# Dense GpSimd copies of the strided Q/K class operands for the coarse QK stage, with scratch buffers re-homed and gathers moved to the sync queue

A Trainium2 kernel in raw Bass for eight cores, reviewed for correctness before it was run.

## The reference

~~~python
import numpy as np
import jax
import jax.numpy as jnp
def _softmax(x, axis=-1):
    return jax.nn.softmax(x, axis=axis)
def _gelu(x):
    return jax.nn.gelu(x, approximate=True)
def _silu(x):
    return jax.nn.silu(x)
def _sigmoid(x):
    return jax.nn.sigmoid(x)
def _layernorm(x, axis=-1, eps=1e-5):
    m = jnp.mean(x, axis=axis, keepdims=True)
    v = jnp.var(x, axis=axis, keepdims=True)
    return (x - m) / jnp.sqrt(v + eps)
def _scatter_add(tgt, idx, src, axis=0):
    return tgt.at[idx].add(src)
def _segment_sum(src, seg, n):
    return jax.ops.segment_sum(src, seg, n)
kernel_name = 'mk_sandwich_d1_jaxref_1024_6fd208'
def setup_inputs(seed: int = 0):
    np.random.seed(seed)
    _w = jnp.asarray
    def _L0_attn_setup():
        import jax, jax.numpy as jnp
        import numpy as np
        _DENSE_LOCAL_W = 32
        _DYADIC = [48, 64, 96, 128, 192, 256, 384, 512, 768, 1024, 1536]
        OFFSETS = sorted(set(range(_DENSE_LOCAL_W + 1)) | set(_DYADIC))
        B, N, D, H = (2, 4096, 1024, 16)
        HD = D // H
        NEG = -1e+30
        def _shift(t, o):
            if o == 0:
                return t
            n = t.shape[2]
            return jnp.pad(t, ((0, 0), (0, 0), (o, 0), (0, 0)))[:, :, :n]
        key = jax.random.key(seed)
        ks = jax.random.split(key, 9)
        alphas = jnp.linspace(0.2, 2.0, H)
        delta = jnp.log1p(jnp.asarray(OFFSETS, dtype=jnp.float32))
        pos_bias = -delta[:, None] * alphas[None, :]
        return {'x': jax.random.normal(ks[0], (B, N, D), jnp.float32), 'qkv_w': jax.random.normal(ks[1], (3 * D, D), jnp.float32) * 0.02, 'qkv_b': jax.random.normal(ks[2], (3 * D,), jnp.float32) * 0.01, 'out_w': jax.random.normal(ks[3], (D, D), jnp.float32) * 0.02, 'out_b': jnp.zeros((D,), jnp.float32), 'gate_w': jax.random.normal(ks[4], (D, D), jnp.float32) * 0.02, 'gate_b': jnp.zeros((D,), jnp.float32), 'pos_bias': pos_bias, 'scale_embed': jax.random.normal(ks[5], (len(OFFSETS), HD), jnp.float32) * 0.02, 'if_gain': 1.0 + jax.random.normal(ks[6], (H,), jnp.float32) * 0.05}
    _L0_attn_in = _L0_attn_setup()
    def _L0_ffn_setup():
        import jax, jax.numpy as jnp
        import numpy as np
        OUT_FEATURES = 512
        IN_FEATURES = 512
        def _unfold_tt(G1, G2):
            W = jnp.einsum('abcd,cefg->abefdg', G1, G2)
            return W.reshape(OUT_FEATURES, IN_FEATURES)
        key = jax.random.key(seed)
        ks = jax.random.split(key, 5)
        std = np.sqrt(2.0 / IN_FEATURES).astype(np.float32)
        x = jax.random.normal(ks[0], (8, 4096, 2 * IN_FEATURES), dtype=jnp.float32)
        G1_R = jax.random.uniform(ks[1], (1, 32, 4, 32), jnp.float32, -std, std)
        G2_R = jax.random.uniform(ks[2], (4, 16, 1, 16), jnp.float32, -std, std)
        G1_I = jax.random.uniform(ks[3], (1, 32, 4, 32), jnp.float32, -std, std)
        G2_I = jax.random.uniform(ks[4], (4, 16, 1, 16), jnp.float32, -std, std)
        bias_real = jnp.zeros((OUT_FEATURES,), jnp.float32)
        bias_imag = jnp.zeros((OUT_FEATURES,), jnp.float32)
        return {'x': x, 'G1_R': G1_R, 'G2_R': G2_R, 'G1_I': G1_I, 'G2_I': G2_I, 'bias_real': bias_real, 'bias_imag': bias_imag}
    _L0_ffn_in = _L0_ffn_setup()
    _d = {
        "L0_attn_x": _L0_attn_in["x"],
        "L0_attn_qkv_w": _L0_attn_in["qkv_w"],
        "L0_attn_qkv_b": _L0_attn_in["qkv_b"],
        "L0_attn_out_w": _L0_attn_in["out_w"],
        "L0_attn_out_b": _L0_attn_in["out_b"],
        "L0_attn_gate_w": _L0_attn_in["gate_w"],
        "L0_attn_gate_b": _L0_attn_in["gate_b"],
        "L0_attn_pos_bias": _L0_attn_in["pos_bias"],
        "L0_attn_scale_embed": _L0_attn_in["scale_embed"],
        "L0_attn_if_gain": _L0_attn_in["if_gain"],
        "L0_ffn_G1_R": _L0_ffn_in["G1_R"],
        "L0_ffn_G2_R": _L0_ffn_in["G2_R"],
        "L0_ffn_G1_I": _L0_ffn_in["G1_I"],
        "L0_ffn_G2_I": _L0_ffn_in["G2_I"],
        "L0_ffn_bias_real": _L0_ffn_in["bias_real"],
        "L0_ffn_bias_imag": _L0_ffn_in["bias_imag"],
    }
    _x0 = _d["L0_attn_x"]
    _d["L0_attn_x"] = jax.random.normal(jax.random.fold_in(jax.random.key(seed), 1), (2, 8192, 1024), dtype=_x0.dtype)
    del _x0
    return _d
def reference(L0_attn_x, L0_attn_qkv_w, L0_attn_qkv_b, L0_attn_out_w, L0_attn_out_b, L0_attn_gate_w, L0_attn_gate_b, L0_attn_pos_bias, L0_attn_scale_embed, L0_attn_if_gain, L0_ffn_G1_R, L0_ffn_G2_R, L0_ffn_G1_I, L0_ffn_G2_I, L0_ffn_bias_real, L0_ffn_bias_imag):
    def _L0_attn_ref(x, qkv_w, qkv_b, out_w, out_b, gate_w, gate_b, pos_bias, scale_embed, if_gain):
        import jax, jax.numpy as jnp
        import numpy as np
        _DENSE_LOCAL_W = 32
        _DYADIC = [48, 64, 96, 128, 192, 256, 384, 512, 768, 1024, 1536]
        OFFSETS = sorted(set(range(_DENSE_LOCAL_W + 1)) | set(_DYADIC))
        B, N, D, H = (2, 4096, 1024, 16)
        HD = D // H
        NEG = -1e+30
        def _shift(t, o):
            if o == 0:
                return t
            n = t.shape[2]
            return jnp.pad(t, ((0, 0), (0, 0), (o, 0), (0, 0)))[:, :, :n]
        b, n, d = x.shape
        qkv = x @ qkv_w.T + qkv_b
        q, k, v = jnp.split(qkv, 3, axis=-1)
        heads = lambda t: t.reshape(b, n, H, HD).transpose(0, 2, 1, 3)
        q, k, v = (heads(q), heads(k), heads(v))
        inv = 1.0 / jnp.sqrt(jnp.asarray(HD, x.dtype))
        qs = jnp.einsum('bhnd,od->bhno', q, scale_embed)
        pos = jnp.arange(n)
        logits = []
        for i, o in enumerate(OFFSETS):
            qk = jnp.einsum('bhnd,bhnd->bhn', q, _shift(k, o))
            lg = qk * inv * (1.0 + qs[..., i]) + pos_bias[i][None, :, None]
            lg = jnp.where(pos[None, None, :] >= o, lg, NEG)
            logits.append(lg)
        logits = jnp.stack(logits, axis=-1)
        p = jax.nn.softmax(logits, axis=-1)
        out = jnp.zeros_like(q)
        for i, o in enumerate(OFFSETS):
            out = out + p[..., i][..., None] * _shift(v, o)
        out = out * if_gain[None, :, None, None]
        out_flat = out.transpose(0, 2, 1, 3).reshape(b, n, d)
        gate = jax.nn.sigmoid(x @ gate_w.T + gate_b)
        return out_flat * gate @ out_w.T + out_b
    def _L0_ffn_ref(x, G1_R, G2_R, G1_I, G2_I, bias_real, bias_imag):
        import jax, jax.numpy as jnp
        import numpy as np
        OUT_FEATURES = 512
        IN_FEATURES = 512
        def _unfold_tt(G1, G2):
            W = jnp.einsum('abcd,cefg->abefdg', G1, G2)
            return W.reshape(OUT_FEATURES, IN_FEATURES)
        W_real = _unfold_tt(G1_R, G2_R)
        W_imag = _unfold_tt(G1_I, G2_I)
        x_real, x_imag = jnp.split(x, 2, axis=-1)
        out_real = x_real @ W_real.T - x_imag @ W_imag.T + bias_real
        out_imag = x_real @ W_imag.T + x_imag @ W_real.T + bias_imag
        return jnp.concatenate([out_real, out_imag], axis=-1)
    x = L0_attn_x
    x = x + _layernorm(_L0_attn_ref(_layernorm(x, axis=-1), L0_attn_qkv_w, L0_attn_qkv_b, L0_attn_out_w, L0_attn_out_b, L0_attn_gate_w, L0_attn_gate_b, L0_attn_pos_bias, L0_attn_scale_embed, L0_attn_if_gain), axis=-1)
    x = x + _layernorm(_L0_ffn_ref(_layernorm(x, axis=-1), L0_ffn_G1_R, L0_ffn_G2_R, L0_ffn_G1_I, L0_ffn_G2_I, L0_ffn_bias_real, L0_ffn_bias_imag), axis=-1)
    return x
~~~

## The kernel before

This version passed the check below.

Parts that the change does not touch are left out, as marked.

~~~python
import contextlib
from collections import defaultdict
import numpy as np
import concourse.bass as bass
import concourse.mybir as mybir
from concourse.bass_utils import run_bass_kernel_spmd
F32 = mybir.dt.float32
F16 = mybir.dt.float16
AF = mybir.ActivationFunctionType
ALU = mybir.AluOpType
AX = mybir.AxisListType
B, N, D, H, HD = 2, 8192, 1024, 16, 64
TOK, HALO, TOT = 2048, 1536, 3584
NG = TOT // 512
NQ = TOK // 128
NU = 16
DENSE = list(range(33))
DYAD = [48, 64, 96, 128, 192, 256, 384, 512, 768, 1024, 1536]
OIDX = {o: i for i, o in enumerate(DENSE + DYAD)}
SLOT_OFF = [32 - s for s in range(33)] + [48] + \
           [256, 192, 128, 64] + [1536, 1024, 512] + [384, 96] + [768]
NS = len(SLOT_OFF)
CGROUPS = [(34, 4, 40, 2), (38, 3, 0, 16), (41, 2, 36, 9), (43, 1, 24, 1)]
LRUN, CRUN = 49, 47
WK = 112
ROW = H * WK
SKEW = ROW + 16
PIMG = 128 * 29696
NEG = -30000.0
CC = 48 + 128 + NS
ENGINES = ("sync", "tensor", "vector", "scalar", "gpsimd")
class Queues:
    def __init__(self):
        self.q = {e: [] for e in ENGINES}
        self.count = defaultdict(int)
    def op(self, eng, fn, *waits, done=True):
        tok = None
        if done:
            self.count[eng] += 1
            tok = (eng, self.count[eng])
        self.q[eng].append((fn, waits, tok, 1))
        return tok
    def dma(self, eng, slot, out, in_, *waits):
        self.count[slot] += 16
        tok = (slot, self.count[slot])
        self.q[eng].append((lambda e: e.dma_start(out=out, in_=in_), waits, tok, 16))
        return tok
    def emit(self, nc, stack):
        sems = {s: stack.enter_context(nc.semaphore("s_" + s)) for s in self.count}
        with nc.Block() as block:
            for eng in ENGINES:
                def body(e, ops=self.q[eng]):
                    seen = {}
                    for fn, waits, tok, amount in ops:
# ... lines 55 to 63 left out
                on_engine(block, eng)(body)
def on_engine(block, eng):
    return {"sync": block.sync, "tensor": block.tensor, "vector": block.vector,
            "scalar": block.scalar, "gpsimd": block.gpsimd}[eng]
def sv(h, off, *dims, p0=0, np_=128):
    pitch = h.shape[1]
    return bass.AP(h, p0 * pitch + off, [[pitch, np_]] + [list(d) for d in dims])
def build_program():
    nc = bass.Bass("TRN2", target_bir_lowering=False)
    t = {}
    def din(name, shape, dtype=F32):
        t[name] = nc.dram_tensor(name, shape, dtype, kind="ExternalInput")
    def dint(name, shape, dtype=F16):
        t[name] = nc.dram_tensor(name, shape, dtype, kind="Internal")
# ... lines 78 to 86 left out
    t["out"] = nc.dram_tensor("out", [TOK, D], F32, kind="ExternalOutput")
# ... lines 88 to 96 left out
    def sb(name, cols, dtype=F16):
        return es.enter_context(nc.sbuf_tensor(name, [128, cols], dtype))
# ... lines 99 to 113 left out
    ps = es.enter_context(nc.psum_tensor("ps", [128, 4096], F32))
# ... lines 115 to 129 left out
    XB = [rx[:, i * 1024:(i + 1) * 1024] for i in range(3)] + [rv.bitcast(F32)[:, 0:1024]]
# ... lines 131 to 141 left out
    def w_load(dst, name, n, *waits):
        c = 8192 // n
        return {i: dma("gpsimd", f"{name}{i}", dst[:, i * c:(i + 1) * c], t[name].ap()[i], *waits) for i in range(n)}
    def w_part(dst, name, i, *waits):
        return dma("gpsimd", f"{name}{i}", dst[:, i * 2048:(i + 1) * 2048], t[name].ap()[i], *waits)
    rqf = rq.bitcast(F32)
    GOFF = [oc * 1024 + 256 for oc in (5, 4)]
# ... lines 149 to 171 left out
    AOFF, TOFF = 7 * 1024 + 256, 6 * 1024 + 256
# ... lines 173 to 202 left out
    def stats(src0, src1, base, *waits, second=None):
        st = [stt_[:, base:base + 6], stt_[:, base + 6:base + 12]]
        op("vector", lambda e: e.bn_stats(st[0], src0), *waits, done=False)
        b1 = op("vector", lambda e: e.bn_stats(st[1], src1), second)
        a = op("vector", lambda e: e.bn_aggr(stt_[:, base + 12:base + 14], stt_[:, base:base + 12]), b1)
# ... lines 208 to 214 left out
    def ln_2(tt, sq):
        x = xr(tt)
        y = rt[:, (tt % 2) * 1024:(tt % 2 + 1) * 1024]
        base = (tt % 2) * 16
        rstd, nmr, mean = (stt_[:, base + k:base + k + 1] for k in (14, 15, 12))
# ... lines 220 to 222 left out
        y1t_tok[tt] = n
        nxt = tt + 8 if tt < 4 else tt + 4
        if nxt >= 8 and not 4 <= tt < 8:
            xfree[nxt] = n
            x_load(nxt)
    def ln_3(tt):
        g = tt // 4
        y = rt[:, (tt % 2) * 1024:(tt % 2 + 1) * 1024]
        for c in range(8):
            tp = op("tensor", lambda e, c=c: e.transpose(ph[:, 3 * 1024 + c * 128:3 * 1024 + (c + 1) * 128],
                                                         y[:, c * 128:(c + 1) * 128], idb[:]),
                    y1t_tok[tt], trfree[0], cc, done=(c == 7))
        y1t_free[tt % 2] = tp
        yt, yo = ysl[g]
# ... lines 237 to 240 left out
    pjn, pjbanks = [0], [3]
    kev, qev = {}, {}
    vst = [None, None]
    vtok = {}
# ... lines 245 to 248 left out
    def fm_chunk(w, wt, g, oc, evict):
        b = pj_bank()
        yt, yo = ysl[g]
        for ic in range(8):
            wof = (oc // 2) * 2048 + ic * 256 + (oc % 2) * 128
            mm = op("tensor", lambda e, ic=ic, wof=wof: e.matmul(
                ps[:, b * 512:(b + 1) * 512], w[:, wof:wof + 128],
                yt[:, yo + ic * 512:yo + (ic + 1) * 512], start=(ic == 0), stop=(ic == 7)),
                wt[oc // 2], bank[b], *(y1tok[4 * g + j] for j in range(4)), done=(ic == 7))
        bank[b] = evict(ps[:, b * 512:(b + 1) * 512], mm)
        return mm
    def k_chunk(g, oc):
        def ev(src, mm):
            kev[g, oc] = op("scalar", lambda e: e.activation(
                rk[:, oc * TOT + g * 512:oc * TOT + (g + 1) * 512], src, AF.Identity, bias=kbc[:, oc:oc + 1]), mm, cc)
            return kev[g, oc]
        return fm_chunk(rw0, wkt, g, oc, ev)
    def q_chunk(g, oc):
        def ev(src, mm):
            qev[g, oc] = op("scalar", lambda e: e.activation(
                rq[:, oc * TOK + (g - 3) * 512:oc * TOK + (g - 2) * 512], src, AF.Identity,
                bias=qbc[:, oc:oc + 1], scale=0.125), mm, cc, *((wst["tok"], *wst["free"]) if g >= 4 and oc >= 4 else ()))
            return qev[g, oc]
        return fm_chunk(rw1, wqt, g, oc, ev)
    def v_chunk(tt, half, eng):
        g, s = tt // 4, tt % 2
        b = pj_bank()
        src = ps[:, b * 512:(b + 1) * 512]
        for ic in range(8):
            yt, yo = ysl[g]
            yo += ic * 512 + (tt % 4) * 128
            mm = op("tensor", lambda e, ic=ic, yo=yo: e.matmul(
                src, yt[:, yo:yo + 128], rw0[:, half * 4096 + ic * 512:half * 4096 + (ic + 1) * 512],
                start=(ic == 0), stop=(ic == 7)), wvt[half], bank[b], y1tok[tt], done=(ic == 7))
        dst = rv[:, s * 1024 + half * 512:s * 1024 + (half + 1) * 512]
        if eng == "scalar":
            bank[b] = op("scalar", lambda e: e.copy(dst, src), mm, vst[s])
        else:
            bank[b] = op("vector", lambda e: e.tensor_copy(dst, src), mm, vst[s])
        vtok[tt, half] = bank[b]
        if half == 1:
            vst[s] = dma("scalar", f"v{s}", bass.AP(t["vimg"], tt * 128 * D, [[D, 128], [1, D]]),
# ... lines 291 to 294 left out
    qkn, rsn = [0], [0]
    rsfree = [None, None]
    sdone, cdone = {}, {}
    rstok = {}
    def qk_pair():
        b = 4 + 2 * (qkn[0] % 2)
        qkn[0] += 1
        return b
    def evict(eng, dst, src, *waits):
        if eng == "scalar":
            return op("scalar", lambda e: e.copy(dst, src), *waits)
        return op(eng, lambda e: e.tensor_copy(dst, src), *waits)
    def s_chunk(b, slot, c8, eng, mm):
        dst = sv(rs, slot * ROW + c8 * 8, [16, WK], [2, 4], [1, 2])
        src = sv(ps, b * 512, [1, WK], [WK, 4], [512, 2])
        bank[b] = bank[b + 1] = evict(eng, dst, src, mm, rsfree[slot])
        return bank[b]
    def local_chunk(qt, c8, eng):
        slot = (rsn[0] // 2) % 2
        rsn[0] += 1
        b = qk_pair()
        g = 3 + qt // 4
        n0 = qt * 128
        for hpl in range(4):
            hp = 4 * c8 + hpl
            for hb in range(2):
                for r in range(2):
                    mm = op("tensor", lambda e, hp=hp, hpl=hpl, hb=hb, r=r: e.matmul(
                        ps[hb * 64:(hb + 1) * 64, (b + r) * 512 + hpl * WK:(b + r) * 512 + (hpl + 1) * WK],
                        rq[r * 64:(r + 1) * 64, hp * TOK + n0 + hb * 64:hp * TOK + n0 + hb * 64 + 64],
                        rk[r * 64:(r + 1) * 64, hp * TOT + HALO + n0 + hb * 64 - 48:
                           hp * TOT + HALO + n0 + hb * 64 + 64],
                        start=True, stop=True, tile_position=(r * 64, hb * 64)),
                        bank[b], bank[b + 1], kev[g, hp], qev[g, hp], done=(hpl == 3 and hb == 1 and r == 1))
        rstok[c8] = s_chunk(b, slot, c8, eng, mm)
        if c8 == 1:
            for hb in range(2):
                rsfree[slot] = dma("sync", f"s{slot}",
                                   bass.AP(t["simg"], (qt * 128 + hb * 64) * SKEW, [[ROW, 64], [1, ROW]]),
                                   rs[hb * 64:(hb + 1) * 64, slot * ROW:(slot + 1) * ROW], rstok[0], rstok[1])
            sdone[qt] = rsfree[slot]
    sq = {}
    for i in range(6):
# ... lines 338 to 340 left out
            cc = constants()
        if 1 <= i < 5:
            ln_2(i - 1, sq[i - 1])
        if i >= 2:
            ln_3(i - 2)
    work = [(k_chunk, g, oc) for g in range(4) for oc in range(8)] + [(q_chunk, 3, oc) for oc in range(8)]
    work += [(k_chunk, 4, oc) for oc in range(8)] + [(q_chunk, 4, oc) for oc in range(4)]
    work += [(k_chunk, 5, oc) for oc in range(8)] + [(q_chunk, 4, oc) for oc in range(4, 8)]
    work += [(q_chunk, 5, oc) for oc in range(8)]
    work += [(c, 6, oc) for c in (k_chunk, q_chunk) for oc in range(8)]
    qk = []
    for n, (chunk, g, oc) in enumerate(work):
        tt = 4 + n // 2
        if n % 2 == 0:
            if n and tt - 1 < NG * 4:
                ln_3(tt - 1)
            if tt < NG * 4:
                ln_2(tt, sq[tt])
        elif tt + 1 < NG * 4:
            sq[tt + 1] = ln_1(tt + 1)
        mm = chunk(g, oc)
        if n % 4 == 3:
            k = n // 4
            if 1 <= k < 5:
                wqt[k - 1] = w_part(rw1, "wq", k - 1, mm, y1t_tok[3 + k])
            if k < 8:
                w_step(k)
            if k >= 6:
                zero_fill(mm)
        if chunk is k_chunk:
            lastk = mm
        elif oc == 7:
            qk += [(qt, c8) for qt in range((g - 3) * 4, (g - 2) * 4) for c8 in range(2)]
        if n % 2 == 1 and qk:
            local_chunk(*qk.pop(0), "vector")
    lastq = mm
    assert not zeros
    vst[0] = vst[1] = y1t_tok[NG * 4 - 1]
    wvt.update(w_load(rw0, "wv", 2, lastk))
    wgt = {}
    LB = [rw1[:, i * 784:(i + 1) * 784] for i in range(2)]
    CB = [rw1[:, 1568 + i * 752:1568 + (i + 1) * 752] for i in range(2)]
    PM = [rw1[:, 3072 + i * 704:3072 + (i + 1) * 704] for i in range(2)]
    PP = [rw1[:, 4480 + i * 704:4480 + (i + 1) * 704] for i in range(2)]
    QS = [rw1[:, 5888 + i * 704:5888 + (i + 1) * 704] for i in range(3)] + \
         [rt[:, i * 704:(i + 1) * 704] for i in range(2)] + [rx.bitcast(F16)[:, 4864:4864 + 704]]
    TB = [rx[:, i * 704:(i + 1) * 704] for i in range(2)]
    TH = [rx[:, 2048 + i * 512:2048 + (i + 1) * 512] for i in range(2)]
    NQS = len(QS)
    qsfree = [lastq] * NQS
    qstok = {}
    s1done, pdone, scat = {}, {}, {}
    gath = {}
    def coarse_qk(u, c8):
        slot = (rsn[0] // 2) % 2
        rsn[0] += 1
        b = qk_pair()
        for hpl in range(4):
            hp = 4 * c8 + hpl
            for k in range(2):
                for r in range(2):
                    mm = op("tensor", lambda e, hp=hp, hpl=hpl, k=k, r=r: e.matmul(
                        ps[k * 64:(k + 1) * 64, (b + r) * 512 + hpl * WK:(b + r) * 512 + (hpl + 1) * WK],
                        sv(rq, hp * TOK + 2 * u + k, [32, 64], p0=r * 64, np_=64),
                        sv(rk, hp * TOT + 2 * u + k, [32, WK], p0=r * 64, np_=64),
                        start=True, stop=True, tile_position=(r * 64, k * 64)),
                        bank[b], bank[b + 1], kev[6, 7], qev[6, 7], done=(hpl == 3 and k == 1 and r == 1))
        rstok[c8] = s_chunk(b, slot, c8, "scalar", mm)
        if c8 == 1:
            rsfree[slot] = dma("scalar", f"s{slot}", bass.AP(t["cimg"], u * 128 * ROW, [[ROW, 128], [1, ROW]]),
                               rs[:, slot * ROW:(slot + 1) * ROW], rstok[0], rstok[1])
            cdone[u] = rsfree[slot]
        return mm
    def coarse_qs(u):
        b = qk_pair()
        for hp in range(8):
            for k in range(2):
                for r in range(2):
                    mm = op("tensor", lambda e, hp=hp, k=k, r=r: e.matmul(
                        ps[k * 64:(k + 1) * 64, (b + r) * 512 + hp * NS:(b + r) * 512 + (hp + 1) * NS],
                        sv(rq, hp * TOK + 2 * u + k, [32, 64], p0=r * 64, np_=64),
                        seb[r * 64:(r + 1) * 64, :], start=True, stop=True, tile_position=(r * 64, k * 64)),
                        bank[b], bank[b + 1], cc, done=(hp == 7 and k == 1 and r == 1))
        s = u % NQS
        dst = sv(QS[s].tensor, QS[s].offset, [NS, 2], [2 * NS, 8], [1, NS])
        src = sv(ps, b * 512, [512, 2], [NS, 8], [1, NS])
        bank[b] = bank[b + 1] = qstok[u] = evict("scalar", dst, src, mm, qsfree[s])
        return mm
    def gather(v):
        s, eng, sm = v % 2, *(("gpsimd", v % 2) if v < NU - 1 else ("sync", 2))
        for k in range(2):
            gl = dma(eng, f"gl{sm}",
                     sv(rw1, s * 784, [1, 16 * LRUN], p0=k * 64, np_=64),
                     bass.AP(t["simg"], (2 * v + k) * SKEW, [[32 * SKEW, 64], [1, 16 * LRUN]]),
                     *(sdone[q] for q in range(NQ)), s1done.get(v - 2), lastq)
        for k in range(2):
            gc = dma(eng, f"gc{sm}",
                     sv(rw1, 1568 + s * 752, [1, 16 * CRUN], p0=k * 64, np_=64),
                     bass.AP(t["cimg"], (2 * v + k) * 64 * ROW, [[SKEW, 64], [1, 16 * CRUN]]),
                     cdone[v], s1done.get(v - 2))
        gp = dma(eng, f"gp{sm}", PM[s], t["pbm"].ap()[v], s1done.get(v - 2), lastq)
        gath[v] = (gl, gc, gp)
    mxd, Zd, rzd = (smx[:, 16 * i:16 * i + 16] for i in range(3))
    expt, dif = {}, {}
    def softmax_a(v):
        s = v % 2
        L, C, T, Q = LB[s], CB[s], TB[s], QS[v % NQS]
        T3 = T.rearrange("p (h s) -> p h s", h=16)
        gl, gc, gp = gath[v]
        def logits(slot0, n, src, first):
            o_ = sv(rx, T.offset + slot0, [NS, 16], [1, n])
            q_ = sv(Q.tensor, Q.offset + slot0, [NS, 16], [1, n])
            return op("vector", lambda e: e.scalar_tensor_tensor(o_, q_, 1.0, src, ALU.add, ALU.mult),
                      *first)
        w = (gl, gc, qstok[v], pdone.get(v - 2))
        logits(0, 33, sv(rw1, L.offset + 16 * 16, [1, 16], [16, 33]), w)
        logits(33, 1, sv(rw1, L.offset, [1, 16], [16, 1]), ())
        for s0, n, p0, st in CGROUPS:
            a = logits(s0, n, sv(rw1, C.offset + p0 * 16, [1, 16], [st * 16, n]), ())
        qsfree[v % NQS] = a
        s1done[v] = op("vector", lambda e: e.tensor_tensor(T, T, PM[s], ALU.add), a, gp)
        m = op("vector", lambda e: e.tensor_reduce(mxd, T3, AX.X, ALU.max), s1done[v])
        mb = sv(smx, 0, [1, 16], [0, NS])
        d = op("vector", lambda e: e.tensor_tensor(T3, T3, mb, ALU.subtract), m)
        dif[v] = d
    def softmax_e(v):
        T = TB[v % 2]
        expt[v] = op("scalar", lambda e: e.activation(T, T, AF.Exp), dif[v])
    def softmax_b(v):
        P_, T = PP[v % 2], TB[v % 2]
        T3 = T.rearrange("p (h s) -> p h s", h=16)
        z = op("vector", lambda e: e.tensor_reduce(Zd, T3, AX.X, ALU.add), expt[v])
        rz = op("vector", lambda e: e.reciprocal(rzd, Zd), z)
        po = P_.rearrange("p (s h) -> p s h", h=16)
        ti = sv(rx, T.offset, [1, NS], [NS, 16])
        rb = sv(smx, 32, [0, NS], [1, 16])
        pdone[v] = op("vector", lambda e: e.tensor_tensor(po, ti, rb, ALU.mult), rz, scat.get(v - 2))
    def scatter(v):
        P_ = PP[v % 2]
        sem = f"sc{v % 2}"
        for k in range(2):
            c = 2 * v + k
            dma("sync", sem, bass.AP(t["plimg"], c * SKEW + 256, [[32 * SKEW, 64], [1, 528]]),
                P_[k * 64:(k + 1) * 64, 0:528], pdone[v], zl[0])
            dma("sync", sem, bass.AP(t["plimg"], c * SKEW, [[32 * SKEW, 64], [1, 16]]),
                P_[k * 64:(k + 1) * 64, 528:544])
        for s0, n, p0, st in CGROUPS:
            scat[v] = dma("sync", sem,
                          bass.AP(t["pcimg"], v * 128 * SKEW + p0 * 16, [[SKEW, 128], [st * 16, n], [1, 16]]),
                          P_[:, s0 * 16:(s0 + n) * 16].rearrange("p (s h) -> p s h", h=16))
    CF = 0
    RB = [(rq, 11776), (rq, 8192), (rq, 9984), (rk, 16384), (rk, 16384 + ROW)]
    PHB = [(rk, 16384 + 2 * ROW), (rq, 13568)]
    def two(h, o):
        return ((h, o), (h, o + 1024))
    VB = [two(rk, 16384 + 3 * ROW + i * 2048) for i in range(3)] + [((rq, 15360), (zt, 0))] + \
         [two(rw1, i * 2048) for i in range(3)]
    PT = [rv, rs]
    prfree, vbfree, ptfree, phfree = [()] * 5, [()] * 7, [None] * 2, {}
    raw, vld, pcp, ptt = {}, {}, {}, {}
    def r_of(U):
        return U % 5 if U < NU else 3 + U % 2
    def ph_of(U):
        return U % 2 if U < NU else 0
    def v_of(U):
        return U % 7 if U < NU else (2, 0, 1)[(U - NU) % 3]
    def raw_load(U, *waits):
        s, kind, idx = r_of(U), "cl"[U // NU], U % NU
        img = t["plimg"] if kind == "l" else t["pcimg"]
        rows, n = (64, ROW) if U < 5 else (32, 1280)
        for p0 in range(0, 128, rows):
            k0 = 512 if p0 % 64 else 0
            raw[U] = dma("sync", f"bp{s}", sv(RB[s][0], RB[s][1] + k0, [1, n], p0=p0, np_=rows),
                         bass.AP(img, (idx * 128 + p0 // 64 * 64) * SKEW + p0 % 64 * ROW + k0, [[ROW, rows], [1, n]]),
                         *prfree[s], *waits)
    def v_load(U):
        s, kind, idx = v_of(U), "cl"[U // NU], U % NU
        for half in range(2):
            if kind == "l":
                src = bass.AP(t["vimg"], (HALO + idx * 128 + half * 64 - 48) * D, [[D, WK], [1, D]])
            else:
                src = bass.AP(t["vimg"], (2 * idx + half) * D, [[32 * D, WK], [1, D]])
            vld[U] = dma("sync", f"bv{s}", sv(*VB[s][half], [1, 1024], np_=WK), src, *vbfree[s],
                         *(vdone[tt] for tt in range(NG * 4)))
    def p_sort(U, hh, eng):
        (h, o), (hr, o_r), r = PHB[ph_of(U)], RB[r_of(U)], r_of(U)
        dst = sv(h, o + hh * 8 * WK, [WK, 8], [1, WK])
        src = sv(hr, o_r + hh * 8, [1, 8], [16, WK])
        pcp[U, hh] = evict(eng, dst, src, raw[U], phfree.get((ph_of(U), hh), lastqk))
        if hh == 1:
            prfree[r] = (pcp[U, 0], pcp[U, 1])
    def p_turn(U, hh, b, eng):
        hd, o = PHB[ph_of(U)]
        for h in range(8):
            tp = op("tensor", lambda e, h=h: e.transpose(
                bass.AP(ph, b * 1024 + h * 128, [[8192, WK], [1, 128]]),
                sv(hd, o + (hh * 8 + h) * WK, [1, WK]), idb[:]), pcp[U, hh], bank[b], done=(h == 7))
        phfree[ph_of(U), hh] = tp
        bank[b] = ptt[U, hh] = evict(eng, PT[U % 2][0:WK, hh * 1024:(hh + 1) * 1024],
                                     bass.AP(ph, b * 1024, [[8192, WK], [1, 1024]]), tp, ptfree[U % 2])
    def pv_unit(U, b):
        s = v_of(U)
        if U >= NU:
            for q in range(2):
                op("tensor", lambda e, q=q: e.matmul(
                    sv(ps, (b + q) * 512, [128, 4], [1, 32], [32, 4]), idb[:],
                    sv(rk, CF + 4 * q * TOK + 4 * (U - NU), [TOK, 4], [64, 32], [1, 4]), start=True, stop=False),
                    cpart[NU - 1], bank[b], bank[b + 1], done=False)
        for half in range(2):
            for hp in range(8):
                for r in range(2):
                    h = 2 * hp + r
                    mm = op("tensor", lambda e, h=h, hp=hp, r=r, half=half: e.matmul(
                        ps[r * 64:(r + 1) * 64, b * 512 + hp * 128 + half * 64:b * 512 + hp * 128 + half * 64 + 64],
                        sv(VB[s][half][0], VB[s][half][1] + h * 64, [1, 64], np_=WK),
                        PT[U % 2][0:WK, h * 128 + half * 64:h * 128 + half * 64 + 64],
                        start=(U < NU), stop=(U < NU or (half == 1 and hp % 4 == 3)), tile_position=(0, r * 64)),
                        ptt[U, 0], ptt[U, 1], vld[U], bank[b], bank[b + 1], done=(hp == 7 and r == 1))
        vbfree[s], ptfree[U % 2] = (mm,), mm
        return mm
    def class_turn(U):
        b = qk_pair()
        p_turn(U, 0, b, "scalar")
        p_turn(U, 1, b + 1, "scalar")
    def class_sort(U):
        p_sort(U, 0, "vector")
        p_sort(U, 1, "vector")
    cpart = {}
    def class_pv(u):
        b = qk_pair()
        mm = pv_unit(u, b)
        src = sv(ps, b * 512, [128, 8], [1, 128])
        dst = sv(rk, CF + u * 128, [TOK, 8], [1, 128])
        bv = sv(cst, 24, [1, 8], [0, 128])
        cpart[u] = bank[b] = bank[b + 1] = op(
            "vector", lambda e: e.tensor_tensor(dst, src, bv, ALU.add), mm, lastqk)
    gslot = {3: 0, 4: 1, 5: 2, 6: 3}
    gtok, thfree, gn = {}, [None, None], [0]
    def g_chunk(g, oc):
        s = gn[0] % 2
        gn[0] += 1
        def ev(src, mm):
            th = op("scalar", lambda e: e.activation(TH[s], src, AF.Tanh, bias=gbc[:, oc:oc + 1], scale=0.5),
                    mm, thfree[s])
            dst = ry[:, gslot[g] * 4096 + oc * 512:gslot[g] * 4096 + (oc + 1) * 512]
            gtok[g, oc] = thfree[s] = op("gpsimd", lambda e: e.tensor_scalar(
                dst, TH[s], hifg[:, oc:oc + 1], hifg[:, oc:oc + 1], ALU.mult, ALU.add), th, gfree[g])
            return th
        return fm_chunk(rw2, wgt, g, oc, ev)
    XS = [rqf[:, 4096 + i * 1024:4096 + (i + 1) * 1024] for i in range(4)]
    obr, fbr = rt[:, 0:1024], rt[:, 1024:2048]
    brt = []
    bias = [(k, i) for i in range(2) for k in (range(-1, 3) if i == 0 else range(3))]
    def bias_step():
        if not bias:
            return
        k, i = bias.pop(0)
        hi = rs[0:2, 2048:3072]
        bs = (rx[0:2, 0:1024], rw1.bitcast(F32)[0:2, 3072:4096])
        dst = (obr, fbr)[i]
        a = brt[-1] if brt else None
        if k < 0:
            for j, nm in enumerate(("ob2", "fb2")):
                bld[j] = dma("gpsimd", f"br{j}", bs[j], t[nm].ap(), pdone[NU - 1])
            bld[2] = op("gpsimd", lambda e: e.memset(rt[:], 0.0), rsfree[0], rsfree[1], qsfree[3], qsfree[4])
            a = op("gpsimd", lambda e: e.memset(sel[:], 0.0), bld[2])
            a = op("gpsimd", lambda e: e.memset(sel[0:2, :], 1.0), a)
        elif k == 0:
            a = op("gpsimd", lambda e: e.tensor_copy(hi, bs[i]), bld[i], a)
        elif k == 1:
            a = op("vector", lambda e: e.tensor_tensor(dst[0:2, :], bs[i], hi, ALU.subtract), a, bld[2])
        else:
            a = op("gpsimd", lambda e: e.tensor_copy(dst[0:1, :], hi[0:1, :]), a)
        brt.append(a)
    bld = {}
    gfree = {}
    lastqk = None
    wbl = wol = None
    gwork = [(g, oc) for g in range(3, NG) for oc in range(8)]
    def g_next(n):
        for _ in range(n):
            if gwork:
                g, oc = gwork.pop(0)
                mm = g_chunk(g, oc)
                if oc == 7:
                    gfree[g + 1] = mm
    wbig, wo_ = rw0, rq
    vwork = [(tt, half) for tt in range(NG * 4) for half in range(2)]
    bank_v, y01free = [None], []
    def v_next(n):
        for _ in range(n):
            if vwork:
                tt, half = vwork.pop(0)
                mm = v_chunk(tt, half, "scalar")
                if (tt, half) == (7, 1):
                    y01free.append(mm)
                if (tt, half) == (11, 1):
                    gfree[3] = mm
                bank_v[0] = mm
    while qk:
        local_chunk(*qk.pop(0), "vector")
        v_next(1)
    NB = 33
    for s in range(NB):
        if s < 16:
            coarse_qk(s, 0)
            v_next(1)
            coarse_qk(s, 1)
            v_next(1)
        if s < 16:
            if s >= 2:
                softmax_a(s - 2)
                softmax_e(s - 2)
            lastqk = coarse_qs(s)
            if s >= 2:
                v_next(1)
            if s in (4, 6, 8, 10):
                wgt[s // 2 - 2] = w_part(rw2, "wg", s // 2 - 2, *y01free)
        elif s == 16:
            v_next(len(vwork))
            gather(15)
            prfree = [(lastqk,)] * 5
            vbfree[0:4] = [(lastqk,)] * 3 + [(lastqk, zl[0])]
            thfree[0] = thfree[1] = qsfree[5]
            ptfree[0], ptfree[1] = vst[0], rsfree[0]
            for u in range(5):
                raw_load(u, scat[u])
            softmax_b(13)
            scatter(13)
            for u in range(4):
                v_load(u)
            g_next(3)
            softmax_a(14)
            g_next(2)
            softmax_e(14)
            class_sort(0)
            op("scalar", None, vst[0], vst[1], rsfree[0], rsfree[1], done=False)
            class_turn(0)
            softmax_b(14)
            scatter(14)
            class_sort(1)
            g_next(3)
            softmax_a(15)
        else:
            w = s - 17
            U = {12: 16, 13: 17, 15: 18}.get(w, w + 5 if w < 11 else None)
            if U is not None:
                raw_load(U, *((scat[U],) if U < NU else (scat[v] for v in range(NU))))
            g_next(2 - w % 2)
            class_turn(w + 1)
            class_sort(w + 2)
            class_pv(w)
            if w == 0:
                softmax_e(15)
                softmax_b(15)
                scatter(15)
                vbfree[4:7] = [(scat[NU - 2], scat[NU - 1], pdone[NU - 1])] * 3
                for u in range(4, 7):
                    v_load(u)
            U = {12: 16, 14: 17, 15: 18}.get(w, w + 7 if w < 9 else None)
            if U is not None:
                v_load(U)
            if w >= 2:
                bias_step()
            if 1 <= w < 9:
                i = w - 1
                wol = dma("gpsimd", "wol", wo_[:, i * 1024:(i + 1) * 1024],
                          bass.AP(t["wo"], i * 1024, [[8192, 128], [1, 1024]]), lastqk)
            if 12 < w < 15:
                i = w - 13
                wbl = dma("gpsimd", "wbl", wbig[:, i * 4096:(i + 1) * 4096],
                          bass.AP(t["wbimg"], i * 4096, [[8192, 128], [1, 4096]]),
                          bank_v[0], wst["free"][0], wst["free"][1])
        if 0 < s < 16:
            gather(s - 1)
        if s < 16 and s - 3 in range(NU):
            softmax_b(s - 3)
            scatter(s - 3)
    while bias:
        bias_step()
    smlast = pdone[NU - 1]
    FO = [rx[:, i * 1024:(i + 1) * 1024] for i in range(2)]
    GA = [rw1[:, (2 + i) * 1024:(3 + i) * 1024] for i in range(2)]
    X2 = [rw1[:, (4 + i) * 1024:(5 + i) * 1024] for i in range(2)]
    XT = [rw1[:, (6 + i) * 1024:(7 + i) * 1024] for i in range(2)]
# ... lines 726 to 730 left out
    def x_again(tt):
        if tt < NQ:
            xsl[tt] = dma("sync", f"xs{tt % 4}", XS[tt % 4],
                          bass.AP(t["xs"], (HALO + tt * 128) * D, [[D, 128], [1, D]]), xsfree[tt % 4])
    opb, ffb, oph = {}, {}, {}
    pjn[0], pjbanks[0] = 0, 4
    def d_pv(tt):
        pvm[tt] = pv_unit(NU + tt, 5)
    def d_gate(tt):
        g = 3 + tt // 4
        src = sv(ps, 5 * 512, [128, 8], [1, 128])
        gsrc = sv(ry, gslot[g] * 4096 + (tt % 4) * 128, [512, 8], [1, 128])
        go = GA[tt % 2].rearrange("p (a n) -> p a n", a=8)
        bank[5] = bank[6] = gat[tt] = op("vector", lambda e: e.tensor_tensor(go, src, gsrc, ALU.mult),
                                         pvm[tt], gtok[g, 7], opm.get(tt - 2), smlast)
    def proj(src, w, wrow, half, *waits, late=None):
        b = pj_bank()
        dst = ps[:, b * 512:(b + 1) * 512]
        op("tensor", lambda e: e.matmul(dst, sel[:], wrow[:, half * 512:(half + 1) * 512], start=True, stop=False),
           bank[b], brt[-1], *waits, done=False)
        for ic in range(8):
            mm = op("tensor", lambda e, ic=ic: e.matmul(
                dst, src[:, ic * 128:(ic + 1) * 128], w[:, ic * 1024 + half * 512:ic * 1024 + (half + 1) * 512],
                start=False, stop=(ic == 7)), late if ic == 4 else None, done=(ic == 7))
        return b, mm
    def d_op(tt, half):
        opb[tt, half], opm[tt] = proj(GA[tt % 2], wo_, obr, half, gat[tt], wol)
        oph[tt, half] = opm[tt]
    def d_ln(tt):
        X = XS[tt % 4]
# ... lines 761 to 766 left out
        for h in range(2):
            x1t[tt] = bank[opb[tt, h]] = op("vector", lambda e, h=h: e.scalar_tensor_tensor(
                Xh[h], src[h], sc(14), Xh[h], ALU.mult, ALU.add), r, xsl[tt])
        op("vector", lambda e: e.tensor_tensor(c1, sc(12), sc(14), ALU.mult), done=False)
        a = stats(Xh[0], Xh[1], 16, x1t[tt])
        q = op("scalar", lambda e: e.activation(sc(30), sc(29), AF.Sqrt, bias=epsc), a)
# ... lines 773 to 776 left out
    def d_tr(tt):
        for q in range(2):
            for c in range(4 * q, 4 * q + 4):
                tp = op("tensor", lambda e, c=c: e.transpose(ph[:, 7 * 1024 + c * 128:7 * 1024 + (c + 1) * 128],
                                                             X2[tt % 2][:, c * 128:(c + 1) * 128], idb[:]),
                        x2t[tt], bank[7], done=(c == 7))
        x2f[tt] = tp
        for q in range(2):
            xtt[tt, q] = op("scalar", lambda e, q=q: e.copy(
                XT[tt % 2][:, q * 512:(q + 1) * 512], ph[:, 7168 + q * 512:7168 + (q + 1) * 512]),
                tp, brt[-1], ffm.get(tt - 2))
        bank[7] = xtt[tt, 1]
    def d_ffn(tt):
        for half in range(2):
# ... lines 791 to 803 left out
    def d_fo(tt):
        src, m = ff_src(tt), fom[tt]
        for h in range(2):
            fo = FO[tt % 2][:, h * 512:(h + 1) * 512]
            fot[tt] = bank[ffb[tt, h]] = op(
                "scalar", lambda e, fo=fo, h=h: e.activation(fo, src[h], AF.Identity, bias=sc(47), scale=sc(46)),
                m, fofree[tt % 2])
    fofree, fot, fom = [brt[-1]] * 2, {}, {}
    def d_out(tt):
        X = XS[tt % 4]
        a = op("gpsimd" if tt < NQ - 2 else "vector",
               lambda e: e.tensor_tensor(X, X, FO[tt % 2], ALU.add), fot[tt], x2t[tt])
        fofree[tt % 2] = a
        xsfree[tt % 4] = dma("sync", f"o{tt % 4}", bass.AP(t["out"], tt * 128 * D, [[D, 128], [1, D]]), X, a)
        odone.append(xsfree[tt % 4])
    bank[3] = trfree[0]
    for tt in range(4):
        x_again(tt)
    for s in range(NQ + 4):
        old, tr, pj = (s - 3 if 0 <= s - 3 < NQ else None, s - 2 if 0 <= s - 2 < NQ else None,
                       s - 1 if 0 <= s - 1 < NQ else None)
        if s + 3 < NQ:
            raw_load(NU + s + 3)
        if s + 1 < NQ:
            p_turn(NU + s + 1, 0, 4, "scalar")
        if s + 2 < NQ:
            p_sort(NU + s + 2, 0, "gpsimd")
        if old is not None:
            d_fin1(old)
        if s < NQ:
            d_pv(s)
            if s + 3 < NQ:
                v_load(NU + s + 3)
        if old is not None:
            d_fin2(old)
# ... lines 839 to 847 left out
        if s + 1 < NQ:
            p_turn(NU + s + 1, 1, 4, "scalar")
        if s + 2 < NQ:
            p_sort(NU + s + 2, 1, "gpsimd")
# ... lines 852 to 940 left out
~~~

## The change

The coarse stage fed TensorE with stride-32 slices of `rq` and `rk`. The change has GpSimd pack each class's K and Q into contiguous buffers (`KC` in `rt`, two alternating `QC` buffers in `zt` and `rx`) one class ahead, so that the matmuls stream unit-stride operands. To free `rt`, the `QS` ring shrinks from six buffers to five, two of them in the upper part of `rx`. The gather DMAs move to the sync queue so that GpSimd is free for the copies.

~~~diff
--- before.py
+++ after.py
@@ -382,16 +382,29 @@
     CB = [rw1[:, 1568 + i * 752:1568 + (i + 1) * 752] for i in range(2)]
     PM = [rw1[:, 3072 + i * 704:3072 + (i + 1) * 704] for i in range(2)]
     PP = [rw1[:, 4480 + i * 704:4480 + (i + 1) * 704] for i in range(2)]
     QS = [rw1[:, 5888 + i * 704:5888 + (i + 1) * 704] for i in range(3)] + \
-         [rt[:, i * 704:(i + 1) * 704] for i in range(2)] + [rx.bitcast(F16)[:, 4864:4864 + 704]]
+         [rx.bitcast(F16)[:, o:o + 704] for o in (4096, 4864)]
     TB = [rx[:, i * 704:(i + 1) * 704] for i in range(2)]
     TH = [rx[:, 2048 + i * 512:2048 + (i + 1) * 512] for i in range(2)]
     NQS = len(QS)
     qsfree = [lastq] * NQS
     qstok = {}
     s1done, pdone, scat = {}, {}, {}
     gath = {}
+    KC, QC = rt, [(zt, 0), (rx.bitcast(F16), 2816)]
+    kcp, qcp = {}, {}
+    kcfree, qcfree = [lastq, lastq], [zl[0], lastq]
+    def class_qk(u, c8):
+        h, o = QC[u % 2]
+        for k in range(2):
+            kcp[u, c8] = op("gpsimd", lambda e, k=k: e.tensor_copy(
+                sv(KC, c8 * 896 + k * WK, [2 * WK, 4], [1, WK]),
+                sv(rk, 4 * c8 * TOT + 2 * u + k, [TOT, 4], [32, WK])), kcfree[c8], kev[6, 7])
+        for k in range(2):
+            qcp[u, c8] = op("gpsimd", lambda e, k=k: e.tensor_copy(
+                sv(h, o + c8 * 512 + k * 64, [128, 4], [1, 64]),
+                sv(rq, 4 * c8 * TOK + 2 * u + k, [TOK, 4], [32, 64])), qcfree[u % 2], qev[6, 7])
     def coarse_qk(u, c8):
         slot = (rsn[0] // 2) % 2
         rsn[0] += 1
         b = qk_pair()
@@ -400,12 +413,13 @@
             for k in range(2):
                 for r in range(2):
                     mm = op("tensor", lambda e, hp=hp, hpl=hpl, k=k, r=r: e.matmul(
                         ps[k * 64:(k + 1) * 64, (b + r) * 512 + hpl * WK:(b + r) * 512 + (hpl + 1) * WK],
-                        sv(rq, hp * TOK + 2 * u + k, [32, 64], p0=r * 64, np_=64),
-                        sv(rk, hp * TOT + 2 * u + k, [32, WK], p0=r * 64, np_=64),
+                        sv(QC[u % 2][0], QC[u % 2][1] + hp * 128 + k * 64, [1, 64], p0=r * 64, np_=64),
+                        sv(KC, hp * 2 * WK + k * WK, [1, WK], p0=r * 64, np_=64),
                         start=True, stop=True, tile_position=(r * 64, k * 64)),
-                        bank[b], bank[b + 1], kev[6, 7], qev[6, 7], done=(hpl == 3 and k == 1 and r == 1))
+                        bank[b], bank[b + 1], kcp[u, c8], qcp[u, c8], done=(hpl == 3 and k == 1 and r == 1))
+        kcfree[c8] = mm
         rstok[c8] = s_chunk(b, slot, c8, "scalar", mm)
         if c8 == 1:
             rsfree[slot] = dma("scalar", f"s{slot}", bass.AP(t["cimg"], u * 128 * ROW, [[ROW, 128], [1, ROW]]),
                                rs[:, slot * ROW:(slot + 1) * ROW], rstok[0], rstok[1])
@@ -417,18 +431,20 @@
             for k in range(2):
                 for r in range(2):
                     mm = op("tensor", lambda e, hp=hp, k=k, r=r: e.matmul(
                         ps[k * 64:(k + 1) * 64, (b + r) * 512 + hp * NS:(b + r) * 512 + (hp + 1) * NS],
-                        sv(rq, hp * TOK + 2 * u + k, [32, 64], p0=r * 64, np_=64),
+                        sv(QC[u % 2][0], QC[u % 2][1] + hp * 128 + k * 64, [1, 64], p0=r * 64, np_=64),
                         seb[r * 64:(r + 1) * 64, :], start=True, stop=True, tile_position=(r * 64, k * 64)),
                         bank[b], bank[b + 1], cc, done=(hp == 7 and k == 1 and r == 1))
+        qcfree[u % 2] = mm
         s = u % NQS
         dst = sv(QS[s].tensor, QS[s].offset, [NS, 2], [2 * NS, 8], [1, NS])
         src = sv(ps, b * 512, [512, 2], [NS, 8], [1, NS])
         bank[b] = bank[b + 1] = qstok[u] = evict("scalar", dst, src, mm, qsfree[s])
         return mm
     def gather(v):
-        s, eng, sm = v % 2, *(("gpsimd", v % 2) if v < NU - 1 else ("sync", 2))
+        s = sm = v % 2
+        eng = "sync"
         for k in range(2):
             gl = dma(eng, f"gl{sm}",
                      sv(rw1, s * 784, [1, 16 * LRUN], p0=k * 64, np_=64),
                      bass.AP(t["simg"], (2 * v + k) * SKEW, [[32 * SKEW, 64], [1, 16 * LRUN]]),
@@ -601,9 +617,9 @@
         a = brt[-1] if brt else None
         if k < 0:
             for j, nm in enumerate(("ob2", "fb2")):
                 bld[j] = dma("gpsimd", f"br{j}", bs[j], t[nm].ap(), pdone[NU - 1])
-            bld[2] = op("gpsimd", lambda e: e.memset(rt[:], 0.0), rsfree[0], rsfree[1], qsfree[3], qsfree[4])
+            bld[2] = op("gpsimd", lambda e: e.memset(rt[:], 0.0), rsfree[0], rsfree[1], lastqk)
             a = op("gpsimd", lambda e: e.memset(sel[:], 0.0), bld[2])
             a = op("gpsimd", lambda e: e.memset(sel[0:2, :], 1.0), a)
         elif k == 0:
             a = op("gpsimd", lambda e: e.tensor_copy(hi, bs[i]), bld[i], a)
@@ -642,13 +658,20 @@
         v_next(1)
     NB = 33
     for s in range(NB):
         if s < 16:
+            if s == 0:
+                class_qk(0, 0)
+                class_qk(0, 1)
+                v_next(2)
             coarse_qk(s, 0)
+            if s < 15:
+                class_qk(s + 1, 0)
             v_next(1)
             coarse_qk(s, 1)
+            if s < 15:
+                class_qk(s + 1, 1)
             v_next(1)
-        if s < 16:
             if s >= 2:
                 softmax_a(s - 2)
                 softmax_e(s - 2)
             lastqk = coarse_qs(s)
@@ -660,9 +683,9 @@
             v_next(len(vwork))
             gather(15)
             prfree = [(lastqk,)] * 5
             vbfree[0:4] = [(lastqk,)] * 3 + [(lastqk, zl[0])]
-            thfree[0] = thfree[1] = qsfree[5]
+            thfree[0], thfree[1] = qsfree[3], qsfree[4]
             ptfree[0], ptfree[1] = vst[0], rsfree[0]
             for u in range(5):
                 raw_load(u, scat[u])
             softmax_b(13)
~~~

## The check

The check is the build for the chip, then a run in the instruction-level simulator with its race detector on. The run must end, and the outputs must be finite and agree with the reference within bounds. The ways it can end:

A. it passes
B. a data race: two accesses to the same memory (SBUF, PSUM or DRAM) that nothing orders, a PSUM bank conflict among them
C. a semaphore race: a wait that different increments can meet, or an increment or clear that is not ordered with a wait and can change what the wait sees
D. deadlock or hang: instructions wait on each other for ever, whether the build finds the cycle, the simulator stops, or the run times out
E. NaN or inf turns up in an output or on the way
F. wrong values: finite, but they differ from the reference by more than the check allows
G. a read of memory that was never written or still holds another tile's data, or an access out of bounds
H. the build refuses the kernel: no space, an operand or instruction that the hardware rules do not allow, or a check of the builder such as low-precision accumulation
I. the chip stops the program with an error

## The review, before the run

The greatest risk is the re-homing of buffers, so `rx` comes first, in fp16 columns (it is an F32 tensor of 3072 columns):

- `TB`: 0–1408 and 1408–2816.
- `QC[1]`: 2816–3840.
- `QS[3]`: 4096–4800. `QS[4]`: 4864–5568.
- `TH[0]`: 4096–5120. `TH[1]`: 5120–6144.

`TB`, `QC[1]` and the `QS` pair are disjoint. `TH[0]` covers all of `QS[3]` and the first 256 columns of `QS[4]`. `TH[1]` covers the remaining 448 columns of `QS[4]`.

**Place of least trust: `thfree[0], thfree[1] = qsfree[3], qsfree[4]` at s == 16.** With `NQS` = 5, `QS[3]` serves u = 3, 8, 13 and `QS[4]` serves u = 4, 9, 14. When the line runs, `softmax_a` has been queued only up to v = 13, the call at s = 15. So `qsfree[3]` is the token of `softmax_a(13)`, but `qsfree[4]` is still that of `softmax_a(9)`.

`coarse_qs(14)` has already put class 14 into `QS[4]`. Its reader, `softmax_a(14)`, is queued after `g_next(3)`. Those three `g_chunk` calls write `TH[0]`, `TH[1]`, `TH[0]` with Tanh on ScalarE.

The first `TH[0]` write waits for `softmax_a(13)`, its matmul and nothing later. The `TH[1]` write waits for `softmax_a(9)`. The matmuls wait on `wgt`, bank 3 and `y1tok`; none depends on `softmax_a(14)`.

In the other direction, `softmax_a(14)` waits on `gl`, `gc`, `qstok[14]` and `pdone[12]`, with `softmax_b(13)` ahead of it on VectorE. That one waits on `expt[13]`, queued on ScalarE before the Tanh. So nothing orders the Tanh writes against VectorE's read of `QS[4]`.

The old code was sound here: only `QS[5]` lay under `TH`, its users were u = 5 and 11, and class 14 sat in `QS[2]` in `rw1`. If the Tanh lands first, class 14 also reads halves of fp32 words as fp16, garbage that may include NaN. The race detector should speak at the conflicting access.

**KC in `rt`.** Eight pairs × 224 = 1792 of 2048 columns; copy and matmul offsets agree (`c8 * 896` = 4 × 224). `kcfree[c8] = mm` is set before `class_qk(s + 1, c8)` is queued. The initial `lastq` follows all LN transposes of `rt` on TensorE. The later memset waits `lastqk`. Safe.

**QC.** 1024 columns each, offsets match. `class_qk(s + 1)` waits on `qcfree` from `coarse_qs(s - 1)`, the last reader of that parity. `zt` starts behind `zl[0]`; `v_load` overwrites it behind `lastqk`. `coarse_qs` has no `qcp` wait, but TensorE already waited for both halves in `coarse_qk`. Safe.

**Source bounds.** K: 31 + 32 × 111 = 3583 < 3584. Q: 31 + 32 × 63 = 2047 < 2048. `kev[6, 7]` and `qev[6, 7]` cover the earlier ScalarE evictions. Later overwrites of `rq` and `rk` wait `lastqk`, which follows the copies through TensorE's waits.

**QS ring otherwise.** `coarse_qs(u)` waits `softmax_a(u - 5)`, already queued. Safe inside the loop.

**Gather semaphores.** Slot v % 2 is incremented again only after `s1done[v - 2]`, which follows waits on `gl`, `gc` and `gp`. Using slot 1 for gather 15 follows the same rule.

**Sync queue order.** `gather(s-1)` needs `s1done[s-3]`; `scatter(s-3)` needs `softmax_b(s-3)`; the next gather needs `softmax_a(s-2)`, fed by an earlier gather. No cycle. At s == 16 the raw loads need only `scat[0..4]` and `lastqk`.

**PSUM, control flow, build.** Bank pairs keep their order, and the merged `if s < 16` keeps its `elif`. GpSimd touches SBUF only, and the AP forms were already used.

Chances: A 4%, B 84%, C 1%, D 1%, E 4%, F 4%, G 1%, H 1%, I 0%.
Forecast: B.

## The result

The version failed with a data race.

~~~text
RaceCondition: Single-core race (core 0)
READ(rx) without proper synchronization with prior op WRITE(rx) which is Activation instruction #327, but this READ is only synchronized with Activation instructions through #323.
Prior Instruction I-8952 : ACT Activation out=[dt.float32@rx_set+2048:[[3072, 128], [1, 512]]] in=[dt.float32@ps_set+1024:[[4096, 128], [1, 512]], dt.float32@cst_set+18:[[220, 128], [1, 1]], 0.5, 0] func=ActivationFunctionType.Tanh  update:S[s_scalar]++1
Current Instruction I-7504 : DVE TensorScalarPtr out=[dt.float32@rx_set:[[3072, 128], [44, 16], [1, 33]]] in=[dt.float16@rx_set+4864:[[6144, 128], [44, 16], [1, 33]], 1, dt.float16@rw1_set+256:[[8192, 128], [1, 16], [16, 33]]] op0=AluOpType.add reverse0=False op1=AluOpType.mult reverse1=False apply_transpose=False is_tensor_scalar_addr=False is_scalar_tensor_tensor=True is_tensor_tensor_scan=False negate_second_output=False  update:S[s_vector]++1
~~~

## The repair

A later version passed the same check. Against the failing version:

~~~diff
--- before.py
+++ after.py
@@ -378,18 +378,19 @@
     vst[0] = vst[1] = y1t_tok[NG * 4 - 1]
     wvt.update(w_load(rw0, "wv", 2, lastk))
     wgt = {}
     LB = [rw1[:, i * 784:(i + 1) * 784] for i in range(2)]
     CB = [rw1[:, 1568 + i * 752:1568 + (i + 1) * 752] for i in range(2)]
     PM = [rw1[:, 3072 + i * 704:3072 + (i + 1) * 704] for i in range(2)]
     PP = [rw1[:, 4480 + i * 704:4480 + (i + 1) * 704] for i in range(2)]
     QS = [rw1[:, 5888 + i * 704:5888 + (i + 1) * 704] for i in range(3)] + \
          [rx.bitcast(F16)[:, o:o + 704] for o in (4096, 4864)]
+    QS = [QS[i] for i in (0, 3, 4, 1, 2)]
     TB = [rx[:, i * 704:(i + 1) * 704] for i in range(2)]
     TH = [rx[:, 2048 + i * 512:2048 + (i + 1) * 512] for i in range(2)]
     NQS = len(QS)
     qsfree = [lastq] * NQS
     qstok = {}
     s1done, pdone, scat = {}, {}, {}
     gath = {}
     KC, QC = rt, [(zt, 0), (rx.bitcast(F16), 2816)]
     kcp, qcp = {}, {}
@@ -678,19 +679,19 @@
             if s >= 2:
                 v_next(1)
             if s in (4, 6, 8, 10):
                 wgt[s // 2 - 2] = w_part(rw2, "wg", s // 2 - 2, *y01free)
         elif s == 16:
             v_next(len(vwork))
             gather(15)
             prfree = [(lastqk,)] * 5
             vbfree[0:4] = [(lastqk,)] * 3 + [(lastqk, zl[0])]
-            thfree[0], thfree[1] = qsfree[3], qsfree[4]
+            thfree[0], thfree[1] = qsfree[1], qsfree[2]
             ptfree[0], ptfree[1] = vst[0], rsfree[0]
             for u in range(5):
                 raw_load(u, scat[u])
             softmax_b(13)
             scatter(13)
             for u in range(4):
                 v_load(u)
             g_next(3)
             softmax_a(14)
~~~

## Which parts matter

Each of these was run through the same check:

- only the part of the repair at lines 387 to 387 (from `TB = [rx[:, i * 704:(i + 1) * 704] for i in range(2)]`) of the failing version: passed the check
- only the part of the repair at lines 687 to 687 (from `thfree[0], thfree[1] = qsfree[3], qsfree[4]`) of the failing version: failed with a data race, as before

## Why

**The fault.** The race comes from the shorter `QS` ring, `[rx.bitcast(F16)[:, o:o + 704] for o in (4096, 4864)]`, which puts class 14 under `TH`; the tokens in `thfree[0], thfree[1] = qsfree[3], qsfree[4]` do not cover the read of that class.

In fp16 columns of `rx`, `QS[3]` is 4096–4800 and `QS[4]` is 4864–5568. `TH[0]` is 4096–5120 and `TH[1]` is 5120–6144, so `QS[4]` lies under both. With `NQS` = 5, `QS[4]` holds classes 4, 9 and 14.

When that line runs at `s == 16`, the latest `softmax_a` queued is that of class 13, so `qsfree[4]` is still the token of `softmax_a(9)`. Class 14 has been in `QS[4]` since `coarse_qs(14)`, and its reader `softmax_a(14)` is queued only after `g_next(3)`. Those three chunks write `TH[0]`, `TH[1]`, `TH[0]` on ScalarE, and no wait on either engine orders them against that read.

**The message.**
- The read at fp16 `rx_set+4864` with 16 × 33 elements is the first `logits` call on `QS[4]`. Its output at `rx_set` and its input at `rw1_set+256` are `TB[0]` and `LB[0]`, hence an even class: 4 or 14. No Tanh is queued by class 4, so it is class 14.
- The write at fp32 `rx_set+2048`, 512 wide, is `TH[0]`. The overlap is fp16 columns 4864–5120.
- The latest ScalarE token that VectorE waits for up to this read is `expt[13]` in `softmax_b(13)` (the read's own `qstok[14]` is older), which makes that #323.
- `vwork` is empty by then: 11 items go in the `while qk` loop and 45 go by the end of `s` = 14. What follows on ScalarE is the eviction of `coarse_qs(15)` (#324) and three Tanh instructions (#325 to #327). So #327 is the third, `oc` = 2. Its bias column `cst_set+18` fits a `gbc` that starts at column 16, but that definition is among the lines left out.

**The repair.** `QS = [QS[i] for i in (0, 3, 4, 1, 2)]` moves the two `rx` buffers to ring places 1 and 2. Their last users are classes 11 and 12. Classes 13, 14 and 15 fall on places 3, 4 and 0, all in `rw1`. No class read after the first Tanh lies under `TH` any more.

This is a cure: the live data and the Tanh output no longer share bytes. The run of this part alone passed.

The second part, `thfree[0], thfree[1] = qsfree[1], qsfree[2]`, failed alone, as before. It changes which token is waited for, but class 14 stays in `rx`. Together with the permutation it names the buffers that really lie under `TH`, but the result does not need it. Every Tanh follows `expt[13]` in ScalarE's queue; that waits on `dif[13]`, which VectorE reaches only after `softmax_a(11)` and `softmax_a(12)`.

No token available at that line could have been right, since `softmax_a(14)` had not been queued yet. Queuing it before that line and making the writes of both `TH` buffers wait on its token could be another way (not run).

**Not settled.** The message reports one pair. By the addresses the second Tanh, into `TH[1]`, conflicts with the same read too, but no run shows it separately. No run shows what values the failing version would have given.

## On a chip

It can do harm on a chip too: if a Tanh lands before VectorE has read class 14's `QS[4]`, that class takes halves of fp32 Tanh results as its fp16 factors, and its logits are wrong. This rests on the code and on the Trainium skill's page "Trainium Architecture — The Big Picture", which says that the engines run in parallel and meet only through semaphores; no chip run is shown.

## The review in hindsight

The review was right in letter and cause. The deciding step was to ask which token each list entry held at the moment the line ran: "`qsfree[4]` is still that of `softmax_a(9)`". It set this against the class then living in the buffer, the one written by `coarse_qs(14)`. It also closed the reverse direction, VectorE waiting for ScalarE, by ending at `expt[13]`, which is the #323 of the message.

One detail was stated without support: "The matmuls wait on `wgt`, bank 3 and `y1tok`". The reported Tanh reads `ps_set+1024`, and 1024 / 512 is bank 2. The 3 in `pjn, pjbanks = [0], [3]` was perhaps taken as a bank number; the body of `pj_bank` is not printed. The conclusion did not depend on it.

## What to carry to other kernels

When a ring of buffers changes length, recompute which slot the last few users fall on, and compare that with every later buffer laid over those slots. A token taken from a list such as `qsfree` covers only readers already queued when the line runs; a reader queued later is not protected by it. Where such a late reader exists, a different index into the list may not help: here renaming the tokens alone still raced, and moving the live data out of the shared bytes passed.
